# Placement of the folded value-output weight steps (VO) in layer 0's attention order, and the projection-ring tail assertion that goes with it

A Trainium2 kernel in raw Bass, reviewed for correctness before it was run.

## The reference

~~~python
import numpy as np
import jax
import jax.numpy as jnp
def _softmax(x, axis=-1):
    return jax.nn.softmax(x, axis=axis)
def _gelu(x):
    return jax.nn.gelu(x, approximate=True)
def _silu(x):
    return jax.nn.silu(x)
def _sigmoid(x):
    return jax.nn.sigmoid(x)
def _layernorm(x, axis=-1, eps=1e-05):
    m = jnp.mean(x, axis=axis, keepdims=True)
    v = jnp.var(x, axis=axis, keepdims=True)
    return (x - m) / jnp.sqrt(v + eps)
def _scatter_add(tgt, idx, src, axis=0):
    return tgt.at[idx].add(src)
def _segment_sum(src, seg, n):
    return jax.ops.segment_sum(src, seg, n)
kernel_name = 'mk_flamingo_gated_d2_seqx_r8_1b9f37'
def setup_inputs(seed: int=0):
    np.random.seed(seed)
    _w = jnp.asarray
    def _rec_inputs():
        import jax
        import jax.numpy as jnp
        _rk = jax.random.key(seed)
        x = -0.0003929 + 0.9999 * jax.random.normal(jax.random.fold_in(_rk, 1), (16, 128, 256), jnp.float32)
        _lenS = 128 - jax.random.randint(jax.random.fold_in(_rk, 7), (16,), 0, max(1, 128 // 4) + 1, jnp.int32)
        _lenS2 = 128 - jax.random.randint(jax.random.fold_in(_rk, 8), (16,), 0, max(1, 128 // 4) + 1, jnp.int32)
        _ctx_1024P = jax.random.normal(jax.random.fold_in(_rk, 11), (16, 16, 128), jnp.float32)
        _ctx_1024c = jax.random.dirichlet(jax.random.fold_in(_rk, 511), 0.3 * jnp.ones((16,), jnp.float32), (16, 128))
        _ctx_1024t = jnp.einsum('bsk,bkd->bsd', _ctx_1024c, _ctx_1024P)
        _ctx_1024t = _ctx_1024t * jax.lax.rsqrt(jnp.mean(jnp.square(_ctx_1024t)) + 1e-12) * 0.953939
        ctx_1024 = 0.000227908 + 0.99994 * (_ctx_1024t + 0.3 * jax.random.normal(jax.random.fold_in(_rk, 611), (16, 128, 128), jnp.float32))
        _validS = jnp.arange(128)[None, :] < _lenS[:, None]
        _validS2 = jnp.arange(128)[None, :] < _lenS2[:, None]
        _causal = jnp.tril(jnp.ones((128, 128), dtype=bool))
        mask_BxS2_bf1 = jnp.ones((16, 128), dtype=bool)
        _g = jax.random.normal(jax.random.fold_in(_rk, 9001), (2, 2), jnp.float32)
        _g = jnp.sign(_g) * jnp.maximum(jnp.abs(_g), 1.0) + (_g == 0) * 1.0
        g_xattn = _g[0]
        g_ffn = _g[1]
        return (x, ctx_1024, mask_BxS2_bf1, g_xattn, g_ffn)
    x, ctx_1024, mask_BxS2_bf1, g_xattn, g_ffn = _rec_inputs()
    def _L0_xattn_setup():
        import jax, jax.numpy as jnp
        import numpy as np
        EPS = 1e-05
        def rmsnorm(x, g, eps=EPS):
            var = jnp.mean(jnp.square(x), axis=-1, keepdims=True)
            return x * jax.lax.rsqrt(var + eps) * g
        key = jax.random.key(seed)
        ks = jax.random.split(key, 8)
        B, Sq, Skv = (2, 512, 64)
        dim, cdim, H, D = (256, 128, 16, 128)
        inner = H * D
        s = lambda f: 1.0 / np.sqrt(f)
        return {'hidden_states': jax.random.normal(ks[0], (B, Sq, dim), jnp.float32), 'encoder_hidden_states': jax.random.normal(ks[1], (B, Skv, cdim), jnp.float32), 'Wq': jax.random.normal(ks[2], (dim, inner), jnp.float32) * s(dim), 'Wk': jax.random.normal(ks[3], (cdim, inner), jnp.float32) * s(cdim), 'Wv': jax.random.normal(ks[4], (cdim, inner), jnp.float32) * s(cdim), 'Wo': jax.random.normal(ks[5], (inner, dim), jnp.float32) * s(inner), 'gq': jnp.ones((D,), jnp.float32), 'gk': jnp.ones((D,), jnp.float32)}
    _L0_xattn_all = _L0_xattn_setup()
    _L0_xattn_in = {k: v for k, v in _L0_xattn_all.items() if k in ('Wq', 'Wk', 'Wv', 'Wo', 'gq', 'gk')}
    del _L0_xattn_all
    def _L0_ffn_setup():
        import jax, jax.numpy as jnp
        import numpy as np
        BLOCK_SIZE = 32
        HIDDEN_SIZE = 256
        MLP_DIM = 2048
        NVFP4_LUT = jnp.array([0.0, 0.5, 1.0, 1.5, 2.0, 3.0, 4.0, 6.0, 0.0, -0.5, -1.0, -1.5, -2.0, -3.0, -4.0, -6.0], dtype=jnp.float32)
        def dequant_nvfp4(W_packed, scales, block=BLOCK_SIZE):
            N = W_packed.shape[0]
            low = W_packed & 15
            high = W_packed >> 4 & 15
            idx = jnp.stack([low, high], axis=-1).reshape(N, -1)
            vals = NVFP4_LUT[idx]
            K = vals.shape[1]
            vals = vals.reshape(N, K // block, block) * scales[:, :, None]
            return vals.reshape(N, K)
        key = jax.random.key(seed)
        ks = jax.random.split(key, 7)
        x = jax.random.normal(ks[0], (4, 32, HIDDEN_SIZE), dtype=jnp.float32)
        gate_W_packed = jax.random.randint(ks[1], (MLP_DIM, HIDDEN_SIZE // 2), 0, 32, dtype=jnp.int32)
        gate_scales = jax.random.uniform(ks[2], (MLP_DIM, HIDDEN_SIZE // BLOCK_SIZE), dtype=jnp.float32) * 0.1 + 0.001
        up_W_packed = jax.random.randint(ks[3], (MLP_DIM, HIDDEN_SIZE // 2), 0, 32, dtype=jnp.int32)
        up_scales = jax.random.uniform(ks[4], (MLP_DIM, HIDDEN_SIZE // BLOCK_SIZE), dtype=jnp.float32) * 0.1 + 0.001
        down_W_packed = jax.random.randint(ks[5], (HIDDEN_SIZE, MLP_DIM // 2), 0, 32, dtype=jnp.int32)
        down_scales = jax.random.uniform(ks[6], (HIDDEN_SIZE, MLP_DIM // BLOCK_SIZE), dtype=jnp.float32) * 0.1 + 0.001
        return {'x': x, 'gate_W_packed': gate_W_packed, 'gate_scales': gate_scales, 'up_W_packed': up_W_packed, 'up_scales': up_scales, 'down_W_packed': down_W_packed, 'down_scales': down_scales}
    _L0_ffn_all = _L0_ffn_setup()
    _L0_ffn_in = {k: v for k, v in _L0_ffn_all.items() if k in ('gate_W_packed', 'gate_scales', 'up_W_packed', 'up_scales', 'down_W_packed', 'down_scales')}
    del _L0_ffn_all
    def _L1_xattn_setup():
        import jax, jax.numpy as jnp
        import numpy as np
        N_HEADS = 16
        N_KV_HEADS = 8
        HEAD_DIM = 128
        D_TEXT = 256
        D_VISION = 128
        GROUPS = N_HEADS // N_KV_HEADS
        key = jax.random.key(seed)
        ks = jax.random.split(key, 6)
        B, T_text, T_vis = (4, 256, 72)
        text_hidden = jax.random.normal(ks[0], (B, T_text, D_TEXT), dtype=jnp.float32)
        vision_tokens = jax.random.normal(ks[1], (B, T_vis, D_VISION), dtype=jnp.float32)
        vision_mask = jnp.ones((B, T_vis), dtype=bool)
        s = 0.02
        Wq = jax.random.normal(ks[2], (D_TEXT, N_HEADS * HEAD_DIM), dtype=jnp.float32) * s
        Wk = jax.random.normal(ks[3], (D_VISION, N_KV_HEADS * HEAD_DIM), dtype=jnp.float32) * s
        Wv = jax.random.normal(ks[4], (D_VISION, N_KV_HEADS * HEAD_DIM), dtype=jnp.float32) * s
        Wo = jax.random.normal(ks[5], (N_HEADS * HEAD_DIM, D_TEXT), dtype=jnp.float32) * s
        return {'text_hidden': text_hidden, 'vision_tokens': vision_tokens, 'vision_mask': vision_mask, 'Wq': Wq, 'Wk': Wk, 'Wv': Wv, 'Wo': Wo}
    _L1_xattn_all = _L1_xattn_setup()
    _L1_xattn_in = {k: v for k, v in _L1_xattn_all.items() if k in ('Wq', 'Wk', 'Wv', 'Wo')}
    del _L1_xattn_all
    def _L1_ffn_setup():
        import jax, jax.numpy as jnp
        import numpy as np
        H = 256
        I_MOE = 176
        I_SH = 704
        E = 8
        TOP_K = 2
        B, S = (1, 256)
        def _silu_and_mul(gu, inter):
            return jax.nn.silu(gu[..., :inter]) * gu[..., inter:]
        key = jax.random.key(seed)
        ks = jax.random.split(key, 7)
        sc = 0.02
        return {'hidden_states': jax.random.normal(ks[0], (B, S, H), jnp.float32), 'W_router': jax.random.normal(ks[1], (E, H), jnp.float32) * sc, 'W_sgate': jax.random.normal(ks[2], (1, H), jnp.float32) * sc, 'Ws_gate_up': jax.random.normal(ks[3], (H, 2 * I_SH), jnp.float32) * sc, 'Ws_down': jax.random.normal(ks[4], (I_SH, H), jnp.float32) * sc, 'We_gate_up': jax.random.normal(ks[5], (E, H, 2 * I_MOE), jnp.float32) * sc, 'We_down': jax.random.normal(ks[6], (E, I_MOE, H), jnp.float32) * sc}
    _L1_ffn_all = _L1_ffn_setup()
    _L1_ffn_in = {k: v for k, v in _L1_ffn_all.items() if k in ('W_router', 'W_sgate', 'Ws_gate_up', 'Ws_down', 'We_gate_up', 'We_down')}
    del _L1_ffn_all
    return {'x': x, 'ctx_1024': ctx_1024, 'mask_BxS2_bf1': mask_BxS2_bf1, 'g_xattn': g_xattn, 'g_ffn': g_ffn, 'L0_xattn_Wq': _L0_xattn_in['Wq'], 'L0_xattn_Wk': _L0_xattn_in['Wk'], 'L0_xattn_Wv': _L0_xattn_in['Wv'], 'L0_xattn_Wo': _L0_xattn_in['Wo'], 'L0_xattn_gq': _L0_xattn_in['gq'], 'L0_xattn_gk': _L0_xattn_in['gk'], 'L0_ffn_gate_W_packed': _L0_ffn_in['gate_W_packed'], 'L0_ffn_gate_scales': _L0_ffn_in['gate_scales'], 'L0_ffn_up_W_packed': _L0_ffn_in['up_W_packed'], 'L0_ffn_up_scales': _L0_ffn_in['up_scales'], 'L0_ffn_down_W_packed': _L0_ffn_in['down_W_packed'], 'L0_ffn_down_scales': _L0_ffn_in['down_scales'], 'L1_xattn_Wq': _L1_xattn_in['Wq'], 'L1_xattn_Wk': _L1_xattn_in['Wk'], 'L1_xattn_Wv': _L1_xattn_in['Wv'], 'L1_xattn_Wo': _L1_xattn_in['Wo'], 'L1_ffn_W_router': _L1_ffn_in['W_router'], 'L1_ffn_W_sgate': _L1_ffn_in['W_sgate'], 'L1_ffn_Ws_gate_up': _L1_ffn_in['Ws_gate_up'], 'L1_ffn_Ws_down': _L1_ffn_in['Ws_down'], 'L1_ffn_We_gate_up': _L1_ffn_in['We_gate_up'], 'L1_ffn_We_down': _L1_ffn_in['We_down']}
def reference(x, ctx_1024, mask_BxS2_bf1, g_xattn, g_ffn, L0_xattn_Wq, L0_xattn_Wk, L0_xattn_Wv, L0_xattn_Wo, L0_xattn_gq, L0_xattn_gk, L0_ffn_gate_W_packed, L0_ffn_gate_scales, L0_ffn_up_W_packed, L0_ffn_up_scales, L0_ffn_down_W_packed, L0_ffn_down_scales, L1_xattn_Wq, L1_xattn_Wk, L1_xattn_Wv, L1_xattn_Wo, L1_ffn_W_router, L1_ffn_W_sgate, L1_ffn_Ws_gate_up, L1_ffn_Ws_down, L1_ffn_We_gate_up, L1_ffn_We_down):
    import jax
    import jax.numpy as jnp
    def _L0_xattn_ref(hidden_states, encoder_hidden_states, Wq, Wk, Wv, Wo, gq, gk):
        import jax, jax.numpy as jnp
        import numpy as np
        EPS = 1e-05
        def rmsnorm(x, g, eps=EPS):
            var = jnp.mean(jnp.square(x), axis=-1, keepdims=True)
            return x * jax.lax.rsqrt(var + eps) * g
        B, Sq, _ = hidden_states.shape
        Skv = encoder_hidden_states.shape[1]
        D = gq.shape[0]
        H = Wq.shape[1] // D
        scale = 1.0 / np.sqrt(D)
        q = (hidden_states @ Wq).reshape(B, Sq, H, D)
        k = (encoder_hidden_states @ Wk).reshape(B, Skv, H, D)
        v = (encoder_hidden_states @ Wv).reshape(B, Skv, H, D)
        q = rmsnorm(q, gq)
        k = rmsnorm(k, gk)
        scores = jnp.einsum('bqhd,bkhd->bhqk', q, k) * scale
        attn = jax.nn.softmax(scores, axis=-1)
        out = jnp.einsum('bhqk,bkhd->bqhd', attn, v)
        out = out.reshape(B, Sq, H * D)
        return out @ Wo
    def _L0_ffn_ref(x, gate_W_packed, gate_scales, up_W_packed, up_scales, down_W_packed, down_scales):
        import jax, jax.numpy as jnp
        import numpy as np
        BLOCK_SIZE = 32
        HIDDEN_SIZE = 256
        MLP_DIM = 2048
        NVFP4_LUT = jnp.array([0.0, 0.5, 1.0, 1.5, 2.0, 3.0, 4.0, 6.0, 0.0, -0.5, -1.0, -1.5, -2.0, -3.0, -4.0, -6.0], dtype=jnp.float32)
        def dequant_nvfp4(W_packed, scales, block=BLOCK_SIZE):
            N = W_packed.shape[0]
            low = W_packed & 15
            high = W_packed >> 4 & 15
            idx = jnp.stack([low, high], axis=-1).reshape(N, -1)
            vals = NVFP4_LUT[idx]
            K = vals.shape[1]
            vals = vals.reshape(N, K // block, block) * scales[:, :, None]
            return vals.reshape(N, K)
        B, S, H = x.shape
        xt = x.reshape(B * S, H)
        Wg = dequant_nvfp4(gate_W_packed, gate_scales)
        Wu = dequant_nvfp4(up_W_packed, up_scales)
        Wd = dequant_nvfp4(down_W_packed, down_scales)
        gate = jnp.einsum('th,nh->tn', xt, Wg)
        up = jnp.einsum('th,nh->tn', xt, Wu)
        gelu = jnp.tanh(0.7978845608028654 * (gate + 0.044715 * gate ** 3)) * gate * 0.5 + gate * 0.5
        inter = gelu * up
        out = jnp.einsum('tn,hn->th', inter, Wd)
        return out.reshape(B, S, H)
    def _L1_xattn_ref(text_hidden, vision_tokens, vision_mask, Wq, Wk, Wv, Wo):
        import jax, jax.numpy as jnp
        import numpy as np
        N_HEADS = 16
        N_KV_HEADS = 8
        HEAD_DIM = 128
        D_TEXT = 256
        D_VISION = 128
        GROUPS = N_HEADS // N_KV_HEADS
        B, T_text, _ = text_hidden.shape
        T_vis = vision_tokens.shape[1]
        scale = jnp.float32(np.sqrt(HEAD_DIM))
        q = (text_hidden @ Wq).reshape(B, T_text, N_HEADS, HEAD_DIM).transpose(0, 2, 1, 3)
        k = (vision_tokens @ Wk).reshape(B, T_vis, N_KV_HEADS, HEAD_DIM).transpose(0, 2, 1, 3)
        v = (vision_tokens @ Wv).reshape(B, T_vis, N_KV_HEADS, HEAD_DIM).transpose(0, 2, 1, 3)
        k = jnp.repeat(k, GROUPS, axis=1)
        v = jnp.repeat(v, GROUPS, axis=1)
        scores = jnp.einsum('bhtd,bhsd->bhts', q, k) / scale
        mask = vision_mask[:, None, None, :]
        scores = jnp.where(mask, scores, -jnp.inf)
        attn = jax.nn.softmax(scores, axis=-1)
        attn = jnp.nan_to_num(attn, nan=0.0)
        out = jnp.einsum('bhts,bhsd->bhtd', attn, v)
        out = out.transpose(0, 2, 1, 3).reshape(B, T_text, N_HEADS * HEAD_DIM)
        return out @ Wo
    def _L1_ffn_ref(hidden_states, W_router, W_sgate, Ws_gate_up, Ws_down, We_gate_up, We_down):
        import jax, jax.numpy as jnp
        import numpy as np
        H = 256
        I_MOE = 176
        I_SH = 704
        E = 8
        TOP_K = 2
        B, S = (1, 256)
        def _silu_and_mul(gu, inter):
            return jax.nn.silu(gu[..., :inter]) * gu[..., inter:]
        orig_shape = hidden_states.shape
        x = hidden_states.reshape(-1, H)
        T = x.shape[0]
        logits = x @ W_router.T
        probs = jax.nn.softmax(logits.astype(jnp.float32), axis=-1)
        rw, sel = jax.lax.top_k(probs, TOP_K)
        rw = rw.astype(x.dtype)
        combine = jnp.zeros((T, E), x.dtype).at[jnp.arange(T)[:, None], sel].add(rw)
        sh = _silu_and_mul(x @ Ws_gate_up, I_SH) @ Ws_down
        shared_out = sh * jax.nn.sigmoid(x @ W_sgate.T)
        gu = jnp.einsum('th,ehi->eti', x, We_gate_up)
        h = _silu_and_mul(gu, I_MOE)
        eo = jnp.einsum('eti,eih->eth', h, We_down)
        sparse_out = jnp.einsum('eth,te->th', eo, combine)
        return (shared_out + sparse_out).reshape(orig_shape)
    x = x + jnp.tanh(g_xattn[0]) * _L0_xattn_ref(_layernorm(x, axis=-1), ctx_1024, L0_xattn_Wq, L0_xattn_Wk, L0_xattn_Wv, L0_xattn_Wo, L0_xattn_gq, L0_xattn_gk)
    x = x + jnp.tanh(g_ffn[0]) * _L0_ffn_ref(_layernorm(x, axis=-1), L0_ffn_gate_W_packed, L0_ffn_gate_scales, L0_ffn_up_W_packed, L0_ffn_up_scales, L0_ffn_down_W_packed, L0_ffn_down_scales)
    x = x + jnp.tanh(g_xattn[1]) * _L1_xattn_ref(_layernorm(x, axis=-1), ctx_1024, mask_BxS2_bf1, L1_xattn_Wq, L1_xattn_Wk, L1_xattn_Wv, L1_xattn_Wo)
    x = x + jnp.tanh(g_ffn[1]) * _L1_ffn_ref(_layernorm(x, axis=-1), L1_ffn_W_router, L1_ffn_W_sgate, L1_ffn_Ws_gate_up, L1_ffn_Ws_down, L1_ffn_We_gate_up, L1_ffn_We_down)
    return x
_drawn_inputs = setup_inputs
def setup_inputs(seed=0):
    import zlib
    import numpy as np
    out = dict(_drawn_inputs(seed))
    spreads = {'g_ffn': (-1.0, 0.6), 'L0_xattn_gq': (1.0, 0.2), 'L0_xattn_gk': (1.0, 0.2)}
    factors = {'L1_xattn_Wq': 8.0,
     'L1_xattn_Wk': 8.0,
     'L1_xattn_Wv': 6.415,
     'L1_xattn_Wo': 6.33,
     'L1_ffn_W_router': 8.0,
     'L1_ffn_W_sgate': 8.0,
     'L1_ffn_Ws_gate_up': 8.0,
     'L1_ffn_Ws_down': 8.0,
     'L1_ffn_We_gate_up': 8.0,
     'L1_ffn_We_down': 8.0}
    for name, (base, spread) in spreads.items():
        noise = np.random.default_rng([zlib.crc32(name.encode()), seed]).standard_normal(out[name].shape)
        drawn = base * np.exp(spread * noise) if base else spread * noise
        out[name] = jnp.asarray(drawn.astype(out[name].dtype))
    for name, factor in factors.items():
        out[name] = (out[name] * factor).astype(out[name].dtype)
    return out
~~~

## The kernel before

This version deadlocked:

~~~text
DeadlockException: Deadlock detected!
simulate(): machine quiescent with 28 timeline(s) still parked — deadlock:
  core 0 I-18247: parked on SemWait { wait: SyncWait { sync_type: semaphore, id: 140, ant_name: Some("cn_ready_a0"), wait_mode: sem_ge_reg, wait_value: None, wait_reg: Some("SP_SP___fori_79_i_snap_82") }, receive_overhead_ns: 0 }
  core 0 I-266: parked on SemWait { wait: SyncWait { sync_type: semaphore, id: 121, ant_name: Some("k_copied_a0"), wait_mode: sem_ge_imm, wait_value: Some(6), wait_reg: None }, receive_overhead_ns: 12 }
  core 0 I-2865: parked on SemWait { wait: SyncWait { sync_type: semaphore, id: 118, ant_name: Some("vo_filled_a0"), wait_mode: sem_ge_imm, wait_value: Some(1), wait_reg: None }, receive_overhead_ns: 8 }
  core 0 I-2867: parked on DeviceAcquire { device: Engine { engine: Activation, component: WAIT_STAGE }, role: OTHER, parts: DeviceParts { mask: 65535, mode: 0 } }
  core 0 I-2868: parked on DeviceAcquire { device: Engine { engine: Activation, component: WAIT_STAGE }, role: OTHER, parts: DeviceParts { mask: 65535, mode: 0 } }
  core 0 I-2869: parked on DeviceAcquire { device: Engine { engine: Activation, component: WAIT_STAGE }, role: OTHER, parts: DeviceParts { mask: 65535, mode: 0 } }
  core 0 I-2870: parked on DeviceAcquire { device: Engine { engine: Activation, component: WAIT_STAGE }, role: OTHER, parts: DeviceParts { mask: 65535, mode: 0 } }
[cut]
~~~

Parts that the change does not touch are left out, as marked.

~~~python
from contextlib import ExitStack
import concourse.bass as bass
from concourse import mybir
F32 = mybir.dt.float32
F32R = mybir.dt.float32r
I32 = mybir.dt.int32
U8 = mybir.dt.uint8
F8 = mybir.dt.float8e3
ALU = mybir.AluOpType
ACT = mybir.ActivationFunctionType
AX = mybir.AxisListType
P = 128
B = 16
D = 256
KD = D // P
H = 16
GB = 4
G = B // GB
N = GB * P
QH = 4
NQ = H // QH
EPS = 1e-5
MASKED = -float(2 ** 100)
SKV = 8
I_SH, I_MOE, E = 704, 176, 8
REST = I_SH % P
FULL = I_SH - REST
# ... lines 28 to 30 left out
class Core:
    def __init__(self, nc, ctx):
# ... lines 33 to 38 left out
        self.bank = [ctx.enter_context(nc.psum_tensor(f"bank{i}", [P, N], F32)) for i in range(8)]
        self.sems = []
        self.x_loaded = self.sem("x_loaded_first"), self.sem("x_loaded_rest")
    def sem(self, name):
        self.sems.append(self.nc.alloc_semaphore(name))
        return self.sems[-1]
    def recycle_semaphores(self, kept):
        self.nc.clear_and_free_semaphores([s for s in self.sems if s not in kept])
        self.sems = list(kept)
        self.nc.all_engine_barrier()
    def sb(self, name, shape, dt=F32):
        return self.ctx.enter_context(self.nc.sbuf_tensor(name, shape, dt))
    def two_views(self, name, shape, ctx):
        offset = (self.nc.sbuf_base + 31) // 32 * 32
        rounded = ctx.enter_context(self.nc.sbuf_tensor(f"{name}_lo", shape, F32R))
# ... lines 54 to 100 left out
class EarlyWeights:
    def __init__(self, nc, core, offset, a):
        def at(name, shape, first):
            return nc.alloc_sbuf_tensor_at(name, shape, F32, offset=offset + 4 * first)
        self.v, self.k, self.o = at("v_early", [P, SKV * P], 0), at("k_early", [P, SKV * P], SKV * P), at("o_early", [P, H, D], 2 * SKV * P)
        self.ctx = at("ctx_early", [P, B, P], 2 * SKV * P + H * D)
# ... lines 107 to 114 left out
def prepare_second(nc, core, Wq, w, a, early, norm):
    kv, rep = SKV, H // SKV
    nq_t, nk_t, nv_t = KD * H // 4, kv // 4, kv // 4
    with ExitStack() as ctx:
        def sb(name, shape, dt=F32):
            return ctx.enter_context(nc.sbuf_tensor(f"{name}_p1", shape, dt))
# ... lines 121 to 139 left out
        with nc.Block() as block:
# ... lines 141 to 208 left out
            def _(dve):
# ... lines 210 to 213 left out
                for n, (kind, i) in enumerate(units):
                    if not is_product(n):
                        continue
                    dve.wait_ge(hi_done, before(n) + 1)
                    nc.vector.tensor_tensor(target(kind, i, 1), bank_view(n, kind), f32(target(kind, i, 0)),
                                            ALU.subtract).then_inc(split_done, 1)
def quad_order(j):
    text = """
        K0 S1 Kc0 X0 EX0 Sm1 W0 R0 Kq0 K1 K2 W1 Rp0 K3 EX1 Kc1 Kq1 Kc2 Kr0 Kc3 X1 T0 R1 Th0 Kq2 S2 Kr1 Tl0 Kq3
        Q0 C0 Rp1 T1 Q1 Kr2 S3 Qv0 Kr3 Sm2 Ch0 KN0 QT0 Cl0 Th1 Qv1 KH0 Qq0 W2 EX2 Sm3 QTc0 Tl1 Q2 R2 Qr0 EX3 C1
        Rp2 Qq1 QT1 Qv2 Q3 Ch1 R3 Qr1 T2 QTc1 Cl1 Qv3 Qq2 Qr2 KT0 Th2 KH1 Tl2 CT0 KTc0 W3 KH2 KT1 Rp3 QT2 C2 Qq3
        KH3 LNA0 KTc1 E0 QTc2 Ch2 E1 T3 KT2 Th3 KTc2 KT3 KTc3 Qp0 Qp1 Qp2 Cl2 QT3 Tl3 QTc3 LNB0 C3 Qr3 Ch3
        CT1 Cl3 Qp3 CN0 S4 Sm4"""
    only = {"LNA": 2, "LNB": 2, "X": 3, "CT": 2, "CN": NQ - 1, "E": NQ}
# ... lines 228 to 233 left out
def second_order():
    early = {(0, 0): "LA0", (0, 1): "LA1", (0, 2): "PL0", (0, 3): "E0 E1", (1, 0): "NA0", (1, 1): "NA1", (1, 2): "LB0", (1, 3): "LB1", (2, 0): "LB2",
             (2, 1): "LB3", (2, 2): "X0 X1", (3, 1): "CM0"}
    late = {(0, 0): "RQ1", (0, 1): "RK0 LA2 LA3", (0, 2): "PL1", (0, 3): "SC0", (1, 0): "LM0 SC1", (1, 1): "NA2 NA3 SC2", (1, 2): "NM0 SC3",
            (1, 3): "NB0 NB1", (2, 0): "NB2 NB3", (2, 1): "NX0 NX1", (2, 3): "RT0 RL0", (3, 1): "RS0", (3, 2): "RQ0", (3, 3): "CN0"}
    early_last = {(0, 2): "PL0", (0, 3): "E0 E1", (1, 0): "NA0", (1, 1): "NA3"}
    late_last = {(0, 0): "RQ1", (0, 1): "RK0", (0, 2): "PL1", (0, 3): "SC0", (1, 0): "NA1 NA2 SC1", (1, 1): "NM0 SC2", (1, 2): "NB0 NB1 SC3",
                 (1, 3): "NB2 NB3", (2, 0): "NX0 NX1", (2, 1): "RT0 RL0", (2, 2): "RS0", (2, 3): "RQ0"}
    final = """
        T0 Th0 Tl0 W0 EX1 S2 R1 Rp1 Sm2 C0 Ch0 Cl0 EA2 RQ1
        T1 Th1 Tl1 W1 EX2 S3 R2 Rp2 Sm3 SH0 C1 Ch1 Cl1 EA3 RK0
        T2 Th2 Tl2 PL0 W2 EX3 R3 Rp3 SH1 C2 Ch2 Cl2 SH2 XF0 WB0
        T3 Th3 Tl3 W3 SH3 WB1 C3 Ch3 Cl3 WB2 SH4 XF1 WB3 SH5 PL1 E0 E1"""
    order = []
    def heads(names, i, k):
        group, j = divmod(k + i // GB - 1, NQ)
        if k + i // GB < G * NQ:
            order.extend((group, name, i % GB, j + 1) for name in names.split())
    def project(i, k):
        group, j = divmod(k - 1, NQ)
        if k < G * NQ:
            order.extend((group, name, i, j) for name in ("Q", "Qc"))
    def beside(words, g, routed):
        for word in words.split():
            name, i = word[:-1], int(word[-1])
            if name in ROUTE:
                if routed >= 0:
                    order.append((routed + 1, name, i, NQ - 1))
            elif name in NEXT:
                if g + 1 < G:
                    order.append((g, name, i, NQ - 1))
            elif g:
                order.append((g - 1, name, i, NQ))
    beside("LB0 LB1 LB2 LB3 X0 X1", -1, -1)
    for i in range(GB):
        project(i, 0)
    heads("S Sm EA EX", 0, 0)
    heads("S Sm EA", 1, 0)
    beside("CM0 CN0", -1, -1)
    order.append((0, "SR", 0, NQ - 1))
    heads("R Rp", 0, 0)
    project(0, 1)
    project(1, 1)
    for k in range(G * NQ - 1):
        g, q = divmod(k, NQ)
        routed = g - 1 if q else g - 2
        for i in range(GB):
            ahead, behind = ((early_last, late_last) if g == G - 1 else (early, late))
            heads("T Th Tl", i, k)
            beside(ahead.get((q, i), ""), g, routed)
            if k:
                heads("W", i, k)
            heads("EX", i + 1, k)
            heads("S", i + 2, k)
            heads("R Rp", i + 1, k)
            heads("Sm", i + 2, k)
            heads("C Ch Cl", i, k)
            beside(" ".join(w for w in behind.get((q, i), "").split() if w[:-1] != "SC"), g, routed)
            beside(" ".join(w for w in behind.get((q, i), "").split() if w[:-1] == "SC"), g, g - 2)
            heads("EA", i + 2, k)
            project(*((i + 2, k + 1) if i < 2 else (i - 2, k + 2)))
    for word in final.split():
        name, i = word.rstrip("0123456789"), int(word[-1])
        if name in ROUTE:
            order.append((G - 1, name, i, NQ - 1))
        elif name in ("SH", "XF", "WB", "E"):
            order.append((G - 1, name, i, NQ))
        else:
            heads(name, i, G * NQ - 1)
    return order
ROUTE = ("SR", "NA", "NM", "NB", "NX", "RT", "RL", "RS", "RQ", "RK", "PL", "SC")
NEXT = ("LNA", "LNB", "LA", "LM", "LB", "X", "CT", "CM", "CN")
PROJ = ("K", "Kc", "Kq", "Kr", "KN", "KH", "KT", "KTc", "Q", "Qc", "Qv", "Qq", "Qr", "Qp", "QT", "QTc")
WEIGHTS = ("WK", "WQ", "VT", "VO")
RING = ("X", "CT", "K", "Q", "KT", "QT", "SR", "NX", "RT", "RK", "XF", "VT", "VO")
DRAINED = {"Kc": "K", "Qc": "Q", "Qv": "Q", "KTc": "KT", "QTc": "QT", "RL": "RT", "PL": "RK"}
def orders_of():
    def each(j, *names):
        return [(name, i, j) for i in range(4) for name in names]
    pre = NQ - 1
    def listed(text):
        return [(word.rstrip("0123"), int(word[-1]), pre) for word in text.split()]
    start = listed("""
        WK0 CT0 CT1 LNA0 K0 Kc0 K1 Kc1 Kq0 LNB0 Kr0 K2 Kc2 Kq1 Kr1 K3 Kc3 Kq2 Kr2 Kq3 Kr3 WQ0 X0 X1 KN0 KH0 KH1 KH2 KH3 VT0 VT1
        Q0 Qv0 Q1 Qq0 QT0 QTc0 Qr0 Qp0 Qv1 VT2 Q2 Qq1 QT1 QTc1 Qr1 Qp1 Qv2 VT3 Q3 Qq2 QT2 QTc2 Qr2 Qp2 Qv3 WK1 Qq3 QT3 QTc3 Qr3 Qp3
        KT0 KTc0 KT1 KTc1 KT2 KTc2 KT3 KTc3""")
    start += [("S", 0, NQ), ("Sm", 0, NQ), ("CN", 0, pre)] + listed("WQ1")
    start += with_weights([s for s in quad_order(NQ) if s[0] not in ("W", "E")], {"Rp0": "VO0", "Rp1": "VO1", "Rp2": "WK2", "Rp3": "WQ2"})
    body = [s for j in range(1, NQ + 1) for s in quad_order(j)]
    first = with_weights(quad_order(1), {"Rp0": "VO2", "Rp1": "VO3", "Rp2": "WK3", "Rp3": "WQ3"})
    first += with_weights(quad_order(2), {"Rp0": "VO4", "Rp1": "VO5"}) + with_weights(quad_order(3), {"Rp0": "VO6", "Rp1": "VO7"}) + quad_order(NQ)
    last = [s for j in range(1, NQ) for s in quad_order(j)
            if s[0] not in NEXT and not (j == NQ - 1 and s[0] in PROJ) and s[2] < NQ]
    last += [("LNF", 0, NQ)] + each(NQ, "W") + [("E", 0, NQ), ("E", 1, NQ)]
    return {"start": start, "first": first, "body": body, "last": last}
def with_weights(order, behind):
    out = []
    for name, i, j in order:
        out.append((name, i, j))
        for word in behind.get(f"{name}{i}", "").split():
            out.append((word[:-1], int(word[-1]), 0))
    return out
def attention(nc, core, block, layer, w, a, gate_up, norm, norm_after, packed, router):
    L = layer
    ctx_dram = a["ctx_1024"]
    with ExitStack() as ctx:
        def sb(name, shape, dt=F32):
            return ctx.enter_context(nc.sbuf_tensor(f"{name}_a{L}", shape, dt))
        def pair(name, shape):
            return [sb(f"{name}_{p}", shape, F32R) for p in ("hi", "lo")]
        sems = {}
        def sem(name):
            if name not in sems:
                sems[name] = core.sem(f"{name}_a{L}")
            return sems[name]
        q = sb("q", [P, 2, QH, N])
        probs = sb("probs", [P, 2, QH, P])
        pt = pair("pt", [P, QH * P])
        pc = pair("pc", [P, 2, GB, QH, P])
        xt = w["xt"] if L == 1 else pair("xt", [P, KD, N])
        cn = pair("cn", [P, GB, P])
        ctx_raw = sb("ctx_raw", [P, GB, P])
        xn = sb("xn", [P, GB, D])
        nmax = sb("nmax", [P, 2, QH])
        nbias = sb("nbias", [P, 2, QH])
        den = sb("den", [P, 2, QH])
        rden = sb("rden", [P, 2, QH])
        if L == 0:
            q_tok = sb("q_tok", [P, 2, QH * P])
            q_sq = sb("q_sq", [P, 2, QH * P])
            k_raw = sb("k_raw", [P, GB, QH * P])
            k_sq = sb("k_sq", [P, 2, QH * P])
            kt = sb("kt", [P, GB, QH * P])
            ct = pair("ct", [P, GB, P])
            small = sb("small", [P, 6])
            k_ss = sb("k_ss", [P, GB * QH])
            k_r = sb("k_r", [P, GB * QH])
            q_ss = sb("q_ss", [P, GB, QH])
            q_r = sb("q_r", [P, 2, GB, QH])
        else:
            cm = sb("cm", [P, GB, P])
            scores = probs
        out_bank = core.bank[0:2]
        proj_bank, s_bank, t_bank, c_bank = core.bank[2:4], core.bank[4:6], core.bank[6], core.bank[7]
        root = float(P) ** -0.5
        def out_of(b):
            return out_bank[b // 2][:, b % 2 * D:(b % 2 + 1) * D]
        def quads(g, j):
            return g * NQ + j
        def nth(per, m, i):
            return m * per + (i + 1)
        def round_of(name, g, j):
            if name in PROJ:
                return quads(g, j + 1)
            if name in NEXT:
                return g + 1
            if name in ROUTE:
                return max(g - 1, 0)
            if name == "E":
                return g
            if name in WEIGHTS:
                return 0
            return quads(g, j)
        per = {"X": 2, "CT": 2, "K": 4, "Q": 4, "KT": 4, "QT": 4, "NX": 2, "SR": 1, "RT": 1, "RK": 1, "XF": 2, "VT": 4, "VO": 8}
        filled = {n: sem(f"{n.lower()}_filled") for n in per if n not in ROUTE and n != "XF" and (L == 0 or n not in WEIGHTS)}
        released = {"X": sem("x_split"), "CT": sem("ct_split"), "K": sem("k_copied"), "KT": sem("kt_copied"),
                    "Q": sem("q_tok_copied" if L == 0 else "q_copied"), "QT": sem("q_copied")}
        if L == 0:
            released.update({"VT": sem("vt_copied"), "VO": sem("vo_split")})
            orders = orders_of()
            rings = {}
            for part, order in orders.items():
                ring = [s for s in order if s[0] in RING]
                shift = len(ring) % 2 if part == "start" else 0
                rings[part] = ring, {s: (n + shift) % 2 for n, s in enumerate(ring)}
            assert all(len(rings[part][0]) % 2 == 0 and rings[part][0][-2:] == rings["start"][0][-2:] for part in ("first", "body"))
        else:
            flat_order = second_order()
            flat_ring = [s for s in flat_order if s[1] in RING]
            released.update(router.released)
            released["XF"] = gate_up.released
        def walk(emit):
            if L == 0:
                for s in orders["start"]:
                    emit("start", -1, *s)
                for s in orders["first"]:
                    emit("first", 0, *s)
                with emit.engine.Fori(1, G - 1) as g:
                    for s in orders["body"]:
                        emit("body", g, *s)
                for s in orders["last"]:
                    emit("last", G - 1, *s)
            else:
                for g, *s in flat_order:
                    emit("flat", g, *s)
        def bank_of(part, g, name, i, j):
            fill = (DRAINED.get(name, name), i, j)
            if L == 0:
                return proj_bank[rings[part][1][fill]] if fill in rings[part][1] else None
            return proj_bank[flat_ring.index((g, *fill)) % 2] if (g, *fill) in flat_ring else None
        @block.sync
        def _(sp):
            def load(g):
                src = ctx_dram[bass.ds(g * GB, GB)].rearrange("b s c -> s b c")
                sp.dma_start(ctx_raw[:, :, :], src).then_inc(sem("ctx_loaded"), 16)
            load(0)
            if L == 0:
                def columns(t):
                    return slice(t * QH * P, (t + 1) * QH * P)
                def tokens(m):
                    own = slice(m * GB, (m + 1) * GB)
                    sp.dma_start(core.x[:, own, :], a["x"][own].rearrange("b s d -> s b d")).then_inc(core.x_loaded[m > 0], 16)
                def keys_of(t):
                    sp.dma_start(w["k_raw"][:, columns(t)], a["L0_xattn_Wk"][:, columns(t)]).then_inc(sem(f"wk_loaded{t}"), 16)
                def queries_of(t):
                    sp.dma_start(w["q_raw"][:, :, columns(t)], a["L0_xattn_Wq"].rearrange("(k p) n -> p k n", p=P)[:, :, columns(t)]).then_inc(sem(f"wq_loaded{t}"), 16)
                keys_of(0)
                tokens(0)
                queries_of(0)
                sp.dma_start(small[:, 4:5], a["L0_xattn_gq"].rearrange("(p a) -> p a", a=1)).then_inc(sem("gains_loaded"), 16)
                sp.dma_start(small[:, 5:6], a["L0_xattn_gk"].rearrange("(p a) -> p a", a=1)).then_inc(sem("gains_loaded"), 16)
                sp.dma_start(w["v_raw"][:, :], a["L0_xattn_Wv"]).then_inc(sem("wv_loaded"), 16)
                keys_of(1)
                queries_of(1)
                sp.dma_start(w["o_raw"][:, :, :], a["L0_xattn_Wo"].rearrange("(h d) e -> d h e", d=P)).then_inc(sem("wo_loaded"), 16)
                for t in range(2, NQ):
                    keys_of(t)
                    queries_of(t)
                for m in range(1, G):
                    tokens(m)
                sp.dma_start(small[:, 0:2], a["g_xattn"].partition_broadcast(P)).then_inc(sem("small_loaded"), 16)
                sp.dma_start(small[:, 2:4], a["g_ffn"].partition_broadcast(P)).then_inc(sem("small_loaded"), 16)
            if L == 1:
                router.load(sp)
            with sp.Fori(1, G) as g:
                sp.wait_ge(sem("cn_ready"), g)
                load(g)
            sp.wait_ge(filled["Q"], 4 * G * NQ)
            if L == 0:
                packed.load(sp)
            else:
                gate_up.load(sp, a)
        @block.tensor
        def _(pe):
            def bank_free(part, g, step):
                if L == 1:
                    at = flat_ring.index((g, *step))
                    if at >= 2:
                        gb, n, i, j = flat_ring[at - 2]
                        pe.wait_ge(released[n], nth(per[n], round_of(n, gb, j), i))
                    return proj_bank[at % 2]
                ring, slots = rings[part]
                at = ring.index(step)
                if at < 2 and part == "start":
                    return proj_bank[slots[step]]
                if at >= 2:
                    before, gb = ring, g
                elif part == "first":
                    before, gb = rings["start"][0], -1
                else:
                    before, gb = rings["body"][0], g - 1
                n, i, j = before[at - 2]
                pe.wait_ge(released[n], nth(per[n], round_of(n, gb, j), i))
                return proj_bank[slots[step]]
            def step(part, g, name, i, j):
# ... lines 499 to 579 left out
                elif name == "C":
                    if i == 0 and j == NQ:
                        pe.wait_ge(sem("cn_ready"), g + 2)
                    pe.wait_ge(sem("pt_ready"), nth(4, m, i))
# ... lines 584 to 587 left out
                elif name == "W":
                    if i == 0:
                        pe.wait_ge(sem("pc_ready"), nth(4, m - 1, GB - 1) + credit("pc_ready"))
                    if i == 0 and j == 1:
                        pe.wait_ge(sem("out_read"), 2 * g + credit("out_read"))
                    if L == 0 and i % 2 == 0:
                        pe.wait_ge(sem("vo_split"), (j - 1) * 2 + i // 2 + 1)
                    hh = (j - 1) * QH + i
                    for b in range(GB):
                        last = three_pass(nc, out_of(b), [a[:, (j - 1) % 2, b, i, :] for a in pc], [a[:, hh, :] for a in w["vo"]],
                                          hh == 0 and b % 2 == 0, hh == H - 1 and b % 2 == 1)
                    last.then_inc(sem("w_done"), 1)
                    return
                elif name == "WB":
                    pe.wait_ge(sem("pc_ready"), nth(4, m - 1, i) + credit("pc_ready"))
                    for h in range(QH):
                        last = three_pass(nc, out_of(i), [a[:, (j - 1) % 2, i, h, :] for a in pc], [a[:, H - QH + h, :] for a in w["vo"]],
                                          False, h == QH - 1 and i % 2 == 1)
                    last.then_inc(sem("w_done"), 1)
                    return
# ... lines 608 to 613 left out
        def _(act):
            def step(part, g, name, i, j):
# ... lines 616 to 646 left out
                elif name == "KTc":
                    if part == "start" and i == 0:
                        act.wait_ge(sem("gain_made"), 1)
                    nc.scalar.activation(kt[:, i, :], bank[:, :], ACT.Copy, scale=w["gain"][:, 0:1]).then_inc(sem("kt_copied"), 1)
# ... lines 651 to 687 left out
        def _(dve):
            def step(part, g, name, i, j):
# ... lines 690 to 754 left out
                elif name == "Sm":
# ... lines 756 to 759 left out
                    else:
# ... lines 761 to 766 left out
                        last.then_inc(sem("max_ready"), 1)
                    if L == 0 and i == 0:
                        dve.wait_ge(sem("q_norm_ready"), nth(4, m, QH - 1))
                    dve.wait_ge(sem("max_ready"), nth(4, m, i))
# ... lines 771 to 794 left out
                elif name == "E":
# ... lines 796 to 799 left out
                    nc.vector.scalar_tensor_tensor(out=here, in0=out_bank[i][:, :], scalar=core.gates[:, L:L + 1], in1=here,
                                                   op0=ALU.mult, op1=ALU.add).then_inc(sem("out_read"), 1)
            for first in ["pc_ready", "out_read"] + (["k_summed"] if L == 0 else []):
                dve.sem_inc(sem(first), credit(first))
            step.engine = dve
            walk(step)
# ... lines 806 to 843 left out
def flamingo(nc, a, out):
    with ExitStack() as whole:
# ... lines 846 to 848 left out
        for layer in range(2):
# ... lines 850 to 853 left out
            else:
                whole.enter_context(nc.sbuf_tensor("router_space", [P, ROUTER_SPACE // 4], F32))
                router = Router(nc, core, a, shared_space)
            home = (nc.sbuf_base + 31) // 32 * 32
            with ExitStack() as ctx:
                def pair(name, shape):
                    return [ctx.enter_context(nc.sbuf_tensor(f"{name}_{p}{layer}", shape, F32R)) for p in ("hi", "lo")]
                def sb(name, shape, dt=F32):
                    return ctx.enter_context(nc.sbuf_tensor(f"{name}{layer}", shape, dt))
# ... lines 863 to 893 left out
class PackedWeights:
    BLOCK = 32
    CODE_BITS = 0xB8 - 256 << 24
    W = 3 * P
    def __init__(self, nc, core, a, offset):
        self.nc, self.a = nc, a
        def at(name, shape, dt=F32):
            tile = nc.alloc_sbuf_tensor_at(f"{name}_dq", shape, dt, offset=self.end)
            self.end += 4 * int(shape[1] if len(shape) == 2 else shape[1] * shape[2] * shape[3])
            return tile
        self.end = offset
# ... lines 905 to 920 left out
    LOADS = 7
# ... lines 922 to 970 left out
def feed_forward(nc, core, early, norm, packed):
    NT = NF0 // P
    LAG = 2
    with ExitStack() as ctx:
        def sb(name, shape, dt=F32):
            return ctx.enter_context(nc.sbuf_tensor(f"{name}_f0", shape, dt))
# ... lines 977 to 979 left out
        def sem(name):
            if name not in sems:
                sems[name] = core.sem(f"{name}_f0")
            return sems[name]
# ... lines 984 to 1007 left out
        def group_order(finish, prepare):
            rest = ["FLUSH 0"] + [f"D {i}" for i in range(NT - LAG, NT)]
            order = []
            for i in range(NT):
                order += steps(f"GU {i}") + (steps(*rest, groups=-1) if finish and i == 0 else [])
                order += steps("E 1", groups=-1) if finish and i == 1 else []
                order += steps(f"A {i}")
                order += steps("E 0", groups=-1) if finish and i == 0 else []
                order += [] if finish else dequantised(i)
                order += steps(f"D {i - LAG}") if i >= LAG else []
                order += steps(*(ahead if finish else late).get(i, []), groups=1) if prepare else []
            return order + (steps(*rest, "E 0", "E 1") if not prepare else [])
        start = steps("SC 0", "CO 0", "VA 0", "LNB 0", "CO 1", "VA 1", "X 0", "X 1", "DG 0", "DD 0", "CO 2", "DG 1", "DD 1", "VA 2", "CO 3") + group_order(False, True)
        orders = {"start": start, "body": group_order(True, True), "last": group_order(True, False)}
        per = {"X": 2, "DG": NT, "DD": NT}
        filled = {n: sem(f"{n.lower()}_filled") for n in per}
        released = {n: sem(f"{n.lower()}_released") for n in filled}
        rings = {}
        for part, order in orders.items():
            ring = [s for s in order if s[0] in per]
            shift = len(ring) % 2 if part == "start" else 0
            rings[part] = ring, {s: (n + shift) % 2 for n, s in enumerate(ring)}
        assert len(rings["body"][0]) % 2 == 0 and rings["start"][0][-2:] == rings["body"][0][-2:]
        def nth(n, m, i):
            return m * n + (i + 1)
        def walk(emit):
            for s in orders["start"]:
                emit("start", 0, *s)
            with emit.engine.Fori(1, G - 1) as g:
                for s in orders["body"]:
                    emit("body", g, *s)
            for s in orders["last"]:
                emit("last", G - 1, *s)
        def wait_past(engine, semaphore, count):
            if not isinstance(count, int) or count > 0:
                engine.wait_ge(semaphore, count)
        with nc.Block() as block:
# ... lines 1045 to 1049 left out
            def _(pe):
                def bank_free(part, g, step):
                    ring, slots = rings[part]
                    k = ring.index(step)
                    if k >= 2 or part != "start":
                        before, gb = (ring, g) if k >= 2 else (rings["body"][0], g - 1)
                        n, i, groups = before[k - 2]
                        pe.wait_ge(released[n], nth(per[n], gb + groups, i))
                    return misc[slots[step]]
                def step(part, g, name, i, groups):
# ... lines 1060 to 1086 left out
                    elif name == "D":
# ... lines 1088 to 1092 left out
                        for b in range(GB):
                            last = three_pass(nc, out_of(b), [v[:, i % (LAG + 1), b * P:(b + 1) * P] for v in hs], [v[:, i, :] for v in w_down],
                                              i == 0 and b % 2 == 0, i == NT - 1 and b % 2 == 1)
                        last.then_inc(sem("down_done"), 1)
                        return
# ... lines 1098 to 1103 left out
            def _(act):
# ... lines 1105 to 1107 left out
                def step(part, g, name, i, groups):
                    m = g + groups
                    bank = misc[rings[part][1][(name, i, groups)]] if name in per else None
                    if name == "X":
                        act.wait_ge(filled[name], nth(2, m, i))
# ... lines 1113 to 1130 left out
            def _(dve):
# ... lines 1132 to 1135 left out
                def step(part, g, name, i, groups):
                    m = g + groups
                    bank = misc[rings[part][1][(name, i, groups)]] if name in per else None
                    if name == "LNA":
                        norm.statistics(dve, m)
# ... lines 1141 to 1207 left out
REGION = 17 * P
TILES = (2 * B * P + E * (P - 1)) // P
PAY = D + 2
SLOTS = 6
DUP = 64
TAIL = I_MOE - P
STACK = DUP + TAIL
TOGETHER = 3
NF = E + 1
ROUTER_SPACE = 33792
class Router:
    def __init__(self, nc, core, a, offset):
# ... lines 1220 to 1248 left out
        self.raw = nc.alloc_sbuf_tensor_at("raw_r", [P, D], F32, offset=self.scratch)
        assert self.end <= offset + ROUTER_SPACE
        self.rows_in = nc.dram_tensor("rows_in", (E * REGION, PAY), F32, kind="Internal").ap()
        self.loaded, self.normed = sem("loaded"), sem("normed")
# ... lines 1253 to 1293 left out
    def scalar_step(self, act, name, m, i, bank):
# ... lines 1295 to 1298 left out
        elif name == "NX":
            act.wait_ge(self.filled["NX"], 2 * m + i + 1)
            if m and i == 0:
                act.wait_ge(self.filled["RT"], m)
            nc.scalar.activation(self.tokens[:, i, :], bank[:, :], ACT.Copy).then_inc(self.released["NX"], 1)
# ... lines 1304 to 1310 left out
    def vector_step(self, dve, name, m, i, bank):
# ... lines 1312 to 1336 left out
        elif name == "RQ":
# ... lines 1338 to 1346 left out
            else:
# ... lines 1348 to 1353 left out
                self.chained(dve, nc.vector.tensor_scalar(chosen[:, 1, :, :], rank[:, :, :], 1.0, None, ALU.is_equal))
        elif name == "PL" and i == 0:
            if m == 0:
                dve.wait_ge(self.counted, 6)
# ... lines 1358 to 1373 left out
    def gpsimd_step(self, pool, name, m, i, bank):
        nc, before, tri, base = self.nc, self.before, self.tri, self.base
        if name == "SR":
            nc.gpsimd.memset(f32(self.ones[:, :]), 1.0).then_inc(self.ones_made, 1)
            nc.gpsimd.memset(f32(before[:, :]), 1.0).then_inc(self.ones_made, 1)
            nc.gpsimd.memset(tri[:, :, :], 1.0).then_inc(self.tri_made, 1)
            for tile, pattern, first, lanes in ((self.pay[:, :, D:D + 1], [[2 * P, B]], 0, 2), (self.facts[:, 2, :, :], [[0, GB], [1, E]], 0, 0),
                                                (base[:, 0, :], [[REGION, E]], 0, 0), (self.lane[:, :], [[0, 1]], 0, 1),
                                                (self.spill[:, :], [[P, 40]], 2 * B * P, 1), (self.number[:, :], [[1, 40]], 0, 0)):
                nc.gpsimd.iota(tile, pattern, base=first, channel_multiplier=lanes, allow_small_or_imprecise_dtypes=True).then_inc(self.counted, 1)
            pool.wait_ge(self.ones_made, 2)
            nc.gpsimd.affine_select(out=before[:, :], in_=f32(before[:, :]), compare_op=ALU.is_gt, fill=0.0, base=0,
# ... lines 1386 to 1396 left out
def routed_feed_forward(nc, core, block, a, out_dram, gate_up, router, home, attended):
    sems = {}
    def sem(name):
        if name not in sems:
            sems[name] = core.sem(f"{name}_f1")
        return sems[name]
# ... lines 1403 to 1423 left out
    act_g = behind("act_g", [P, 2, N])
    assert free[0] <= nc.sbuf_usable_end
    ds = [at("ds_hi", router.end, [P, SLOTS, D], F32R), ds_lo]
    expert_f, first, local, expert_i, row_i = [at(n, router.scratch + 160 * k, [P, 40], t) for k, (n, t) in enumerate(
        (("expert_f", F32), ("first", F32), ("local", F32), ("expert_i", I32), ("row_i", I32)))]
    past, pad_rows = at("past", router.scratch + 800, [P, 40, E]), at("pad_rows", router.scratch + 2080, [P, PAY])
    number, spill, goal, dest, base = router.number, router.spill, router.goal, router.dest, router.base
# ... lines 1431 to 1438 left out
    rows_out = nc.dram_tensor("rows_out", (2 * B * P + TILES * P, D), F32, kind="Internal").ap()
    by_token = rows_out[0:2 * B * P].rearrange("(b s r) d -> s b (r d)", s=P, r=2)
    out_bank, misc, g_bank, u_bank = core.bank[0:2], core.bank[2:4], core.bank[4:6], core.bank[6:8]
    AHEAD = 15
    LAST = G - 1
# ... lines 1444 to 1469 left out
    def slot(s):
        m, i = divmod(s, SLOTS)
        out = steps(f"GU {s}")
        if i == 0 and s:
            out += finish(m - 1)
        if m and i == 1:
            out += steps(f"E {m - 1} 1")
        out += steps(f"A {s}")
        if i == 0 and s:
            out += steps(f"E {m - 1} 0")
        if s == AHEAD - 1:
            out += steps("XT 0")
        if s == 3:
            out += steps("D 0 0", "D 0 1")
        elif i >= 2 and s != 2:
            out += steps(f"D {m} {i - 2}")
        return out + steps(*extras.get(s, []))
# ... lines 1487 to 1513 left out
    def routing(step):
        return step[0], step[1], step[2] if len(step) > 2 else 0, routing_bank(step)
    @block.sync
    def _(sp):
# ... lines 1518 to 1541 left out
        for k in range(3):
            sp.wait_ge(sem(f"y_sent{k}"), 16 * len(range(k, TILES, 3)))
        sp.wait_ge(filled["X"], 2 * G)
        for m in range(G):
            if m == 2:
                sp.wait_ge(sem("ge_filled"), TILES)
            sp.dma_start(y_tok[m], by_token[:, m * GB:(m + 1) * GB, :]).then_inc(sem(f"y_back{m}"), 16)
        def store(first, batches):
            sp.dma_start(out_dram[first:first + batches].rearrange("b s d -> s b d"), core.x[:, first:first + batches, :]).then_inc(sem("stored"), 16)
        for m in range(LAST):
            sp.wait_ge(sem("combined"), m + 1)
# ... lines 1553 to 1558 left out
    def _(pe):
# ... lines 1560 to 1569 left out
        for step in order:
# ... lines 1571 to 1597 left out
            elif name == "D":
# ... lines 1599 to 1601 left out
                if m == 0:
                    pe.wait_ge(sem("ds_split"), i + 1)
                if i == 0 and m:
                    pe.wait_ge(sem("out_freed"), 2 * m)
                elif i == 0:
                    pe.wait_ge(*attended["sums_read"])
                for b in range(GB):
                    toks = slice(b * P, (b + 1) * P)
                    if i < SLOTS - 1:
                        last = three_pass(nc, out_of(b), [v[:, s % 3, toks] for v in hs], [v[:, i, :] for v in ds], i == 0 and b % 2 == 0, False)
                    else:
                        nc.tensor.matmul(out_of(b), hs[0][:, s % 3, toks], ds[0][:, i, :], start=False, stop=False)
# ... lines 1614 to 1725 left out
    def _(dve):
# ... lines 1727 to 1733 left out
        def table():
# ... lines 1735 to 1749 left out
            chained(nc.vector.tensor_tensor(over, over, nt.unsqueeze(1).to_broadcast([P, 40, E]), ALU.mult))
            chained(nc.vector.tensor_reduce(first[:, :], over, AX.X, ALU.add))
            chained(nc.vector.tensor_tensor(local[:, :], number[:, :], first[:, :], ALU.subtract))
            chained(nc.vector.scalar_tensor_tensor(out=local[:, :], in0=expert_f[:, :], scalar=float(E), in1=local[:, :], op0=ALU.is_lt, op1=ALU.mult))
            chained(nc.vector.tensor_scalar(goal[:, :], expert_f[:, :], float(E), n[:, 0:1], ALU.is_ge, ALU.mult))
            chained(nc.vector.scalar_tensor_tensor(out=expert_f[:, :], in0=expert_f[:, :], scalar=float(E), in1=expert_f[:, :], op0=ALU.is_lt, op1=ALU.mult))
            chained(nc.vector.scalar_tensor_tensor(out=first[:, :], in0=expert_f[:, :], scalar=float(REGION), in1=goal[:, :], op0=ALU.mult, op1=ALU.add))
            nc.vector.tensor_copy(expert_i[:, :], expert_f[:, :])
            nc.vector.scalar_tensor_tensor(out=row_i[:, :], in0=local[:, :], scalar=float(P), in1=first[:, :], op0=ALU.mult,
                                           op1=ALU.add).then_inc(sem("table_ready"), 1)
        for step in order:
# ... lines 1761 to 1869 left out
_INS = ["x", "ctx_1024", "mask_BxS2_bf1", "g_xattn", "g_ffn",
# ... lines 1871 to 1874 left out
def kernel(**inputs):
# ... lines 1876 to 1880 left out
    for name in _INS:
# ... lines 1882 to 1885 left out
        aps[name] = nc.dram_tensor(f"in_{name}", v.shape, mybir.dt.from_np(v.dtype), kind="ExternalInput").ap()
    out = nc.dram_tensor("out", (B, P, D), F32, kind="ExternalOutput").ap()
# ... lines 1888 to 1891 left out
~~~

## The change

The eight VO steps build layer 0's folded value-output weights in the two shared projection banks while attention is already running. The change moves each pair from behind `Rp0`/`Rp1` to behind `Kc3` and `KTc3`, so the bank a VO fill takes over has been drained by steps earlier in the common order. The start part now ends its ring in a VO fill and QT3. The tail assertion therefore compares `first` and `body` with `body`, whose tail the loop relies on.

~~~diff
--- before.py
+++ after.py
@@ -317,12 +317,12 @@
         WK0 CT0 CT1 LNA0 K0 Kc0 K1 Kc1 Kq0 LNB0 Kr0 K2 Kc2 Kq1 Kr1 K3 Kc3 Kq2 Kr2 Kq3 Kr3 WQ0 X0 X1 KN0 KH0 KH1 KH2 KH3 VT0 VT1
         Q0 Qv0 Q1 Qq0 QT0 QTc0 Qr0 Qp0 Qv1 VT2 Q2 Qq1 QT1 QTc1 Qr1 Qp1 Qv2 VT3 Q3 Qq2 QT2 QTc2 Qr2 Qp2 Qv3 WK1 Qq3 QT3 QTc3 Qr3 Qp3
         KT0 KTc0 KT1 KTc1 KT2 KTc2 KT3 KTc3""")
     start += [("S", 0, NQ), ("Sm", 0, NQ), ("CN", 0, pre)] + listed("WQ1")
-    start += with_weights([s for s in quad_order(NQ) if s[0] not in ("W", "E")], {"Rp0": "VO0", "Rp1": "VO1", "Rp2": "WK2", "Rp3": "WQ2"})
+    start += with_weights([s for s in quad_order(NQ) if s[0] not in ("W", "E")], {"Kc3": "VO0", "KTc3": "VO1", "Rp2": "WK2", "Rp3": "WQ2"})
     body = [s for j in range(1, NQ + 1) for s in quad_order(j)]
-    first = with_weights(quad_order(1), {"Rp0": "VO2", "Rp1": "VO3", "Rp2": "WK3", "Rp3": "WQ3"})
-    first += with_weights(quad_order(2), {"Rp0": "VO4", "Rp1": "VO5"}) + with_weights(quad_order(3), {"Rp0": "VO6", "Rp1": "VO7"}) + quad_order(NQ)
+    first = with_weights(quad_order(1), {"Kc3": "VO2", "KTc3": "VO3", "Rp2": "WK3", "Rp3": "WQ3"})
+    first += with_weights(quad_order(2), {"Kc3": "VO4", "KTc3": "VO5"}) + with_weights(quad_order(3), {"Kc3": "VO6", "KTc3": "VO7"}) + quad_order(NQ)
     last = [s for j in range(1, NQ) for s in quad_order(j)
             if s[0] not in NEXT and not (j == NQ - 1 and s[0] in PROJ) and s[2] < NQ]
     last += [("LNF", 0, NQ)] + each(NQ, "W") + [("E", 0, NQ), ("E", 1, NQ)]
     return {"start": start, "first": first, "body": body, "last": last}
@@ -405,9 +405,9 @@
             for part, order in orders.items():
                 ring = [s for s in order if s[0] in RING]
                 shift = len(ring) % 2 if part == "start" else 0
                 rings[part] = ring, {s: (n + shift) % 2 for n, s in enumerate(ring)}
-            assert all(len(rings[part][0]) % 2 == 0 and rings[part][0][-2:] == rings["start"][0][-2:] for part in ("first", "body"))
+            assert all(len(rings[part][0]) % 2 == 0 and rings[part][0][-2:] == rings["body"][0][-2:] for part in ("first", "body"))
         else:
             flat_order = second_order()
             flat_ring = [s for s in flat_order if s[1] in RING]
             released.update(router.released)
~~~

## The check

The check is the build for the chip, then a run in the instruction-level simulator with its race detector on. The run must end, and the outputs must be finite and agree with the reference within bounds. The ways it can end:

A. it passes
B. a data race: two accesses to the same memory (SBUF, PSUM or DRAM) that nothing orders, a PSUM bank conflict among them
C. a semaphore race: a wait that different increments can meet, or an increment or clear that is not ordered with a wait and can change what the wait sees
D. deadlock or hang: instructions wait on each other for ever, whether the build finds the cycle, the simulator stops, or the run times out
E. NaN or inf turns up in an output or on the way
F. wrong values: finite, but they differ from the reference by more than the check allows
G. a read of memory that was never written or still holds another tile's data, or an access out of bounds
H. the build refuses the kernel: no space, an operand or instruction that the hardware rules do not allow, or a check of the builder such as low-precision accumulation
I. the chip stops the program with an error

## The review, before the run

**The old cycle.** In the start part's quad 4 (no X or CT there) the ring ran K0 K1 K2 VO0 K3. `bank_free` makes VO0 wait for the fill two before it, K1: `nth(4, quads(-1,5)=1, 1)` = 6. That is the parked `k_copied_a0` wait. Kc1 comes after VO0 in the common order, and the dump shows Activation instructions queued up next to the parked `vo_filled_a0` ≥ 1 wait. PE waited for VectorE, VectorE at its own part of VO0 for ACT, and ACT for PE.

**New first position, after Kc3.**
- The ring is K0 K1 K2 K3 VO0 Q0 Q1. VO0 waits for K2, count 7, and Kc2 precedes it.
- Q0 waits for K3, and Kc3 precedes it.
- Q1 waits for `vo_split` ≥ 1, from a step before Q1 on every engine.
- K3 still waits for Kc1, which is later in the list. Only EX1 lies between them, and it needs S1 and Sm1, so PE is not needed again.
- In quad 3, X joins: K0 X0 K1 K2 K3 VO6 X1 Q0. VO6 waits for K2, X1 for K3, Q0 for VO6. All are drained earlier.

**New second position, after KTc3.**
- The ring is KT2 KT3 VO1 QT3. VO1 waits for KT2 (KTc2 earlier) and QT3 for KT3 (KTc3 earlier).
- In quad 2, CT1 follows QT3 and waits for VO5, which is earlier.
- The next quad's K0 waits for the VO fill, and the fill after K0 waits for QT3 or CT1.

**Bank parity.**
- The start ring has 24 + 16 + 2 = 42 fills, so `shift` is 0 and its last slot is 1.
- `first` has 18 + 20 + 20 + 16 = 74, and `body` has 16 + 18 + 18 + 16 = 68. All are even, so every part begins on slot 0 with its predecessor in slot 0.

**The changed assertion.** The start ring now ends VO1, QT3 instead of KT3, QT3. The `first` branch of `bank_free` reads `rings["start"][0]` itself, so its fill 0 waits for `nth(8, 0, 1)` = 2 on `vo_split`, which is right. Only `body` and `last` assume the body's tail. `first` ends in `quad_order(NQ)` with no VO, so its tail is (KT,3,4), (QT,3,4), as in `body`. At g = 1 the count is `nth(4, quads(0,5), 3)` = 24. KT rounds 0 to 5 give 24 increments by then.

**Consumers of VO.** W waits `(j - 1) * 2 + i // 2 + 1`.
- Quad 1 needs VO0 and VO1, both in start.
- Quads 2, 3 and 4 need VO2–3, VO4–5 and VO6–7, each issued one quad earlier.
- The largest wait is 8, which equals the number of VO fills; later groups find it already met.

**Lookups.** `with_weights` keys on name plus index, so `Kc3` and `KTc3` match once per quad. The entries (VO, i, 0) are unique in each ring, so `ring.index` and the slot dictionary agree, and `bank_of` finds the bank for the draining engines. WK and WQ keep their places behind Rp2 and Rp3, one quad before use.

**Races and values.** The bank is released by `vo_split`, the last step of its split. Moving the step alters no shape or arithmetic. `packed.load` waits for all 64 Q fills, which PE reaches well after VO7, so the raw output weights should be finished with.

**Least trusted place.** The bodies of the VO step on PE, ACT and DVE are not shown. Neither is the memory behind `o_raw`, `v_raw` and `vo`. The previous run stopped at the first VO, so the VO split, the first W on folded weights and everything later were not exercised in that run. A missing order or a shared buffer there would show only now. No shown line suggests one.

Chances: A 0.67, B 0.08, C 0.03, D 0.09, E 0.02, F 0.06, G 0.02, H 0.02, I 0.01.

Forecast: A

## The result

The version passed the check.

## Why

**What the earlier run decides.** In the common order of the start part's quad 4, VO0 stood right after `Rp0`; `Kc1` stands later, after `K3` and `EX1`. The ring there read K0 K1 K2 VO0 K3, so VO0's `bank_free` named K1. Its count is `nth(4, 1, 1)` = 6, the parked wait on `k_copied_a0`. Another parked wait, `vo_filled_a0` ≥ 1, has Activation instructions queued beside it. The tensor engine at VO0 needed `Kc1`, and the engine due to reach `Kc1` stood at its own part of VO0. That the second waiter is Activation is read from the neighbouring instruction numbers; the `Kc` branch, which VectorE runs, is not printed.

**First new place.** Behind `Kc3` the ring reads K0 K1 K2 K3 VO Q0 Q1, except in quad 3, where X0 follows K0 and X1 follows VO, so that X1 waits for K3 and Q0 for VO. An inserted fill changes three predecessors:
- VO waits for K2, drained at `Kc2`.
- Q0 waits for K3, drained at `Kc3`.
- Q1 waits for VO itself.

All three drains come earlier in the order. A slip to `Kc1` would keep K2 as VO's predecessor but put `Kc2` behind VO, and the same cycle would return.

**A forward wait that is harmless.** K3 still waits for K1, whose `Kc1` follows it. Between them stands only `EX1`, which by its name needs S1 and Sm1, both earlier. The draining engine need not pass any step that wants the tensor engine again.

**Second new place.** Behind `KTc3` the ring reads KT2 KT3 VO QT3. VO waits for KT2 and QT3 for KT3, with `KTc2` and `KTc3` earlier. After it, K0 of the next quad takes VO's bank; in quad 2, CT1 takes it instead. Either follows the VO step.

**Bank parity.** The start ring has 24 + 16 + 2 = 42 fills, `first` has 18 + 20 + 20 + 16 = 74 and `body` 16 + 18 + 18 + 16 = 68. All are even, so `shift` is 0 and fills two apart share a bank across the seams too. One VO too many in `first` would make its length odd, and the assertion would refuse it.

**The seams.** The start ring now ends in VO1, QT3. `before, gb = rings["start"][0], -1` reads that real tail. K0 of `first` therefore waits for `vo_split` ≥ `nth(8, 0, 1)` = 2, and K1 for `q_copied` ≥ 8, the two QT rounds of the start part. The loop uses `before, gb = rings["body"][0], g - 1` even at g = 1, where the true predecessor is `first`. The new assertion checks that `first` ends as `body` does. At g = 1 the KT count is 24, from two rounds in start and four in `first`. With the old assertion kept, the build would have stopped, since start no longer ends in KT3, QT3.

**Consumers.** W waits for `(j - 1) * 2 + i // 2 + 1`, at most 8, the number of VO fills. Each pair is made one quad before its use.

**Not settled.** The bodies of VO are not printed, so the order inside its split rests on the pass alone. Leaving only the second VO behind `Rp1` was not run; the printed order shows no cycle there.

## On a chip

No chip run is shown. The bank hand-over rests on semaphore counts in the code, so it should not depend on the simulator's timing. The Trainium skill's page "PSUM — Partial Sum Buffer" says that overlapping accesses by two engines to one bank and quadrant raise an error and can spoil data, so a release signalled before its last bank access would matter there.

## The review in hindsight

The forecast was right. The step that decided it was rebuilding the old cycle from the dump, `nth(4, quads(-1,5)=1, 1)` = 6, and then finding the predecessor of VO and of the two fills after it in each quad. It also saw that the `first` branch reads the start ring itself, so the start part's changed tail is counted correctly and the loosened assertion guards what the loop uses.

There is one real flaw. "The next quad's K0 waits for the VO fill" does not hold after quad 2. There the ring ends VO5, QT3, CT1, so K0 takes QT3's bank and X0 takes CT1's; VO5's bank goes to CT1, as the line just above it says. All of these drains come earlier in the order, so the verdict is not affected.

The doubt about the VO bodies was fair, since the previous run stopped at the first VO; the pass now covers them.

## What to carry to other kernels

When a fill is inserted into a two-bank ring that all engines walk in one common order, work out again the predecessor of the new fill and of the two fills after it. A wait on a drain that comes later in the order can be met only if the draining engine can finish that drain without needing, directly or through another engine, anything the waiting engine issues after the wait. Recount ring lengths for parity, and check at each seam which part's tail the wait really names.
